# A change to a kernel

A Trainium2 kernel in raw Bass. Each change is traced through the code before it is run; then its result is given, and at the end why.

## The inputs

From the reference program:

~~~python
kernel_name = 'mk_gnn_resnorm_d1_gnn_r8_cb563f'
_drawn_inputs = setup_inputs
def setup_inputs(seed: int=0):
    np.random.seed(seed)
    _w = jnp.asarray
    def _rec_inputs():
        import jax
        import jax.numpy as jnp
        _gk = jax.random.key(seed)
        x = -0.0008691 + 1 * jax.random.normal(jax.random.fold_in(_gk, 1), (12500, 128), jnp.float32)
        _s = jax.random.randint(jax.random.fold_in(_gk, 2), (100000,), 0, 12500, jnp.int32)
        _d = jax.random.randint(jax.random.fold_in(_gk, 3), (100000,), 0, 12500, jnp.int32)
        _loop = jnp.arange(12500, dtype=jnp.int32)
        src = jnp.concatenate([_s, _d, _loop])
        dst = jnp.concatenate([_d, _s, _loop])
        _o = jnp.argsort(dst, stable=True)
        src = src[_o]
        dst = dst[_o]
        return (x, src, dst)
    x, src, dst = _rec_inputs()
    def _L0_gnn_setup():
        import jax, jax.numpy as jnp
        import numpy as np
        N_NODES = 1250
        N_EDGES = 80000
        D_IN = 128
        D_OUT = 128
        key = jax.random.key(seed)
        ks = jax.random.split(key, 8)
        x = jax.random.normal(ks[0], (N_NODES, D_IN), dtype=jnp.float32)
        edge_index = jax.random.randint(ks[1], (2, N_EDGES), 0, N_NODES, dtype=jnp.int64)
        batch = jnp.zeros((N_NODES,), dtype=jnp.int64)
        s_in = 1.0 / np.sqrt(D_IN)
        s_out = 1.0 / np.sqrt(D_OUT)
        W_lin = jax.random.uniform(ks[2], (D_OUT, D_IN), jnp.float32, -s_in, s_in)
        b_lin = jax.random.uniform(ks[3], (D_OUT,), jnp.float32, -s_in, s_in)
        W_gate = jax.random.uniform(ks[4], (1, D_IN), jnp.float32, -s_in, s_in)
        b_gate = jax.random.uniform(ks[5], (1,), jnp.float32, -s_in, s_in)
        W_out = jax.random.uniform(ks[6], (D_OUT, D_OUT), jnp.float32, -s_out, s_out)
        b_out = jax.random.uniform(ks[7], (D_OUT,), jnp.float32, -s_out, s_out)
        return {'x': x, 'edge_index': edge_index, 'batch': batch, 'W_lin': W_lin, 'b_lin': b_lin, 'W_gate': W_gate, 'b_gate': b_gate, 'W_out': W_out, 'b_out': b_out}
    _L0_gnn_all = _L0_gnn_setup()
    _L0_gnn_in = {k: v for k, v in _L0_gnn_all.items() if k in ('W_lin', 'b_lin', 'W_gate', 'b_gate', 'W_out', 'b_out')}
    del _L0_gnn_all
    return {'x': x, 'src': src, 'dst': dst, 'L0_gnn_W_lin': _L0_gnn_in['W_lin'], 'L0_gnn_b_lin': _L0_gnn_in['b_lin'], 'L0_gnn_W_gate': _L0_gnn_in['W_gate'], 'L0_gnn_b_gate': _L0_gnn_in['b_gate'], 'L0_gnn_W_out': _L0_gnn_in['W_out'], 'L0_gnn_b_out': _L0_gnn_in['b_out']}
def setup_inputs(seed=0):
    import zlib
    import numpy as np
    out = dict(_drawn_inputs(seed))
    spreads = {}
    factors = {}
    for name, (base, spread) in spreads.items():
        noise = np.random.default_rng([zlib.crc32(name.encode()), seed]).standard_normal(out[name].shape)
        drawn = base * np.exp(spread * noise) if base else spread * noise
        out[name] = jnp.asarray(drawn.astype(out[name].dtype))
    for name, factor in factors.items():
        out[name] = (out[name] * factor).astype(out[name].dtype)
    return out
~~~

## The kernel

This version passes the check below. Parts that the changes do not touch are left out, as marked.

~~~python
import numpy as np
import concourse.bass as bass
from concourse import mybir
from contextlib import ExitStack
F32 = mybir.dt.float32
BF16 = mybir.dt.bfloat16
I32 = mybir.dt.int32
ALU = mybir.AluOpType
ACT = mybir.ActivationFunctionType
AX = mybir.AxisListType
ENGINE = mybir.EngineType
P = 128
NODES, FEAT, EDGES = 12500, 128, 212500
BLOCKS = -(-NODES // P)
LAST_ROWS = NODES - (BLOCKS - 1) * P
DST_BITS, ROW_BITS, PLACE_BITS = 14, 14, 7
KEY_BASE = 0x40000000
DST_MASK, ROW_MASK, PLACE_MASK, BLOCK_MASK = (1 << DST_BITS) - 1, (1 << ROW_BITS) - 1, P - 1, 127
LAST_KEY = KEY_BASE | (BLOCKS * P - 1) << DST_BITS
LOG_COLS, LOG_ROWS = 7, 7
LOG_BIG = LOG_COLS + LOG_ROWS
LOG_KEYS = LOG_BIG + 3
BCOLS = 1 << LOG_COLS
SHORT = [(k, s) for k in range(1, LOG_COLS) for s in reversed(range(k))]
SETS = 2
BIG = (5, 8)
PARTS = (((0, 2), (2, 5)), ((0, 4), (4, 8)))
JOINT = (2, 4)
LAGS = (4, 2)
COLS = tuple(n * BCOLS for n in BIG)
KEYS = tuple(P * n for n in COLS)
KEY_AT = (1, 2 + KEYS[0])
MAIN_COLS = (639, 1021)
REST_ROWS = (0, 20)
EDGE_AT = (0, P * MAIN_COLS[0])
KEY_COLS = tuple(main + (rest > 0) for main, rest in zip(MAIN_COLS, REST_ROWS))
TAIL_ROWS = 17
T = 40
SET_TILES = (639, 1022)
TILES = sum(SET_TILES)
SET_CHUNKS = tuple(-(-n // T) for n in SET_TILES)
FIRST_CHUNK = (0, SET_CHUNKS[0])
CHUNKS = sum(SET_CHUNKS)
SET_SLOTS = tuple(n + BLOCKS - 1 for n in SET_TILES)
SET_ROUNDS = tuple(-(-n // T) for n in SET_SLOTS)
FIRST_ROUND = (0, SET_ROUNDS[0])
ROUNDS = sum(SET_ROUNDS)
RING = 5
WINDOW = 4
BATCH = 4
NB = T // BATCH
PLACES_AT = 5
WIDTH = FEAT + 1
ROW = FEAT + 2
NODE_ROWS, NODE_COLS = 125, 100
SORT_ROUNDS = 13
SORT_AHEAD = 104
PREPS = 3
ROW_SETS = 5
BLANKS = 7
SPILLS = ((0, 40), (40, 80), (80, BLOCKS))
TURN = 3
X_PARTS = 10
BIAS_PARTS = 3
BATCHES = [(at, min(TURN, NODE_COLS - at)) for at in range(0, NODE_COLS, TURN)]
NEG = -1.0e30
FAR = 1.0e6
TINY = 1e-16
GB = 7
GROUPS = BLOCKS // GB
Z = 4
FINAL = ((0, 56), (56, BLOCKS))
def check_shapes():
    assert NODE_ROWS * NODE_COLS == NODES and EDGES % P and sum(P * m + r for m, r in zip(MAIN_COLS, REST_ROWS)) == EDGES
    assert (WINDOW - 1) * T >= BLOCKS - 1 and NODES < BLOCKS * P and RING == WINDOW + 1
    for h in range(SETS):
        assert KEY_COLS[h] <= COLS[h] and SET_TILES[h] * P >= P * MAIN_COLS[h] + REST_ROWS[h] and SET_TILES[h] < BIG[h] * BCOLS
        assert batches_upto(FIRST_ROUND[h] + SET_ROUNDS[h]) * BATCH - batches_upto(FIRST_ROUND[h]) * BATCH - SET_SLOTS[h] < 2
    assert SET_SLOTS[0] % BATCH == 0 and FIRST_CHUNK[1] * T * P <= KEYS[0] and TAIL_ROWS * P > SET_CHUNKS[1] * T * P - KEYS[1] + 1
    for n, (lo, hi) in enumerate(SPILLS):
        assert (SET_CHUNKS[0] + 1 + n) * T - SET_TILES[0] >= hi or hi == BLOCKS
        assert n == 0 or lo >= n * T
    assert FINAL[0][1] % GB == 0 and FINAL[0][1] <= (SET_ROUNDS[1] - 1) * T - SET_TILES[1] - 1
    assert BLOCKS % GB == 0 and GROUPS % 2 == 0 and all(batches_of(r) % 2 == 0 for r in range(ROUNDS))
def set_of_round(r):
    h = int(r >= FIRST_ROUND[1])
    return h, r - FIRST_ROUND[h]
def chunk_of(r):
    h, n = set_of_round(r)
    return FIRST_CHUNK[h] + n if n < SET_CHUNKS[h] else None
def set_of_chunk(c):
    h = int(c >= FIRST_CHUNK[1])
    return h, c - FIRST_CHUNK[h]
def prepared_in(r):
    if r + 2 < FIRST_CHUNK[1] + PREPS:
        return r + 2
    h, n = set_of_round(r)
    c = FIRST_CHUNK[h] + n + PREPS
    return c if h == 1 and c < CHUNKS else None
def prepared_upto(r):
    return 2 + sum(prepared_in(q) is not None for q in range(r))
def chunks_upto(r):
    return sum(chunk_of(q) is not None for q in range(r))
def tiles_of(c):
    h, n = set_of_chunk(c)
    return min(T, SET_TILES[h] - n * T)
def batches_of(r):
    h, n = set_of_round(r)
    return -(-min(T, SET_SLOTS[h] - n * T) // BATCH)
def batches_upto(r):
    return sum(batches_of(q) for q in range(r))
def slots_upto(r):
    return batches_upto(r) * BATCH
def last_use(c):
    h, n = set_of_chunk(c)
    slot = min(n * T + T - 1 + BLOCKS - 1, SET_SLOTS[h] - 1)
    return batches_upto(FIRST_ROUND[h] + slot // T) + (slot % T) // BATCH + 1
def steps_before():
    to_cols, to_rows = {}, {}
    steps = len(SHORT)
    for k in range(LOG_COLS, LOG_KEYS + 1):
        steps += 1 + max(0, k - LOG_BIG)
        to_cols[k] = steps
        steps += min(k - LOG_COLS, LOG_ROWS)
        to_rows[k] = steps
        steps += LOG_COLS
    return to_cols, to_rows, steps
def by_turns(h, steps, lag):
    order = []
    for n in range(len(steps) + lag):
        if n < len(steps):
            order.append((h, 0) + steps[n])
        if n >= lag:
            order.append((h, 1) + steps[n - lag])
    return order
def kinds(k, *lengths):
    return [(k, kind, n) for kind, length in lengths for n in range(length)]
def stretches(h):
    def turned(k):
        return kinds(k, ("turned", min(k - LOG_COLS, LOG_ROWS)), ("back", 1))
    here = kinds(LOG_COLS, ("signs", 1), ("rows", LOG_COLS))
    for k in range(LOG_COLS + 1, LOG_KEYS + 1):
        here += kinds(k, ("signs", 1))
        for step in kinds(k, ("big", max(0, k - LOG_BIG))):
# ... lines 145 to 159 left out
def sort_orders():
    short = [(1, g) + step for step in kinds(0, ("short", len(SHORT))) for g in range(2)]
    ahead = [(0, g) + step for step in kinds(0, ("short", len(SHORT))) for g in range(2)]
    ahead += [step for steps in stretches(0) for step in steps]
    late = short + [step for steps in stretches(1) for step in steps]
    return ahead, late
def sort_slice(late, r, j):
    if r >= SORT_ROUNDS:
        return []
    parts, left = SORT_ROUNDS * NB, len(late) - SORT_AHEAD
    n = r * NB + j
    return late[SORT_AHEAD + n * left // parts:SORT_AHEAD + (n + 1) * left // parts]
def turnings(steps):
    return [step for step in steps if step[3] in ("forth", "back")]
def as_float(bits):
    return float(np.array([bits], np.uint32).view(np.float32)[0])
def graph_attention(nc, x, src, dst, w_lin, b_lin, w_gate, b_gate, w_out, b_out, out):
    check_shapes()
    with ExitStack() as ctx:
        def sb(name, shape, dt=F32):
            return ctx.enter_context(nc.sbuf_tensor(name, shape, dt))
        def sem(name):
            return ctx.enter_context(nc.semaphore(name))
        table = nc.dram_tensor("node_table", (NODES, ROW), F32).ap()
        skeys = nc.dram_tensor("sorted_keys", (KEY_AT[1] + KEYS[1] + TAIL_ROWS * P,), I32).ap()
        kept_sums = nc.dram_tensor("kept_sums", (P, BLOCKS * ROW), F32).ap()
# ... lines 186 to 197 left out
        def early_sb(width, rows=P):
            start = early_at + sum(early.values())
            early[start] = width
            assert start + width <= RING * T * ROW
            return ring[0:rows, start:start + width]
# ... lines 203 to 230 left out
        prev_place_i, block_i = sb("prev_place_i", [T, 1], I32), sb("block_i", [T, 2], I32)
        dst_f, tile_ends = sb("dst_f", [T, P]), [sb(f"tile_ends{k}", [T, 2]) for k in range(PREPS)]
        row_f = [sb(f"row_f{k}", [T, P]) for k in range(ROW_SETS)]
        drop_x = [sb(f"drop_x{k}", [T, P]) for k in range(WINDOW)]
        prev_place = [sb(f"prev_place{k}", [T, 1]) for k in range(PREPS)]
        ends = sb("ends", [T, 2, WINDOW])
        ended = sb("ended", [T, WINDOW, T])
# ... lines 238 to 246 left out
        pe_at = [sb(f"pe_at{k}", [1, T], I32) for k in range(2)]
        pen = [sb(f"pen{k}", [T, 2, P]) for k in range(PREPS)]
        pen_tile = [sb(f"pen_tile{k}", [T, P]) for k in range(PREPS)]
        goes_on = [sb(f"goes_on{k}", [T, 1]) for k in range(PREPS)]
        gather_at = [sb(f"gather_at{k}", [P, T], I32) for k in range(PREPS)]
        drops = [sb(f"drops{k}", [P, T]) for k in range(2)]
        tile_pen = [sb(f"tile_pen{k}", [1, T]) for k in range(PREPS)]
        run_max, run_max2, seg_max = sb("run_max", [T, P]), sb("run_max2", [T, P]), sb("seg_max", [T, P])
        carry = sb("carry", [1, T + 1])
# ... lines 256 to 260 left out
        def group_in(buf, at):
            return buf[:, at:at + GB * FEAT].rearrange("p (c f) -> p c f", f=FEAT)
# ... lines 263 to 288 left out
        bank = [ctx.enter_context(nc.psum_tensor(f"bank{k}", [P, 512], F32)) for k in range(8)]
# ... lines 290 to 297 left out
        def tile_ps(slot):
            return bank[slot // 2][:, (slot % 2) * 256:(slot % 2) * 256 + ROW]
# ... lines 300 to 313 left out
        ends_ready, ended_summed, slots_placed = sem("ends_ready"), sem("ended_summed"), sem("slots_placed")
        rows_chosen, places_ready, drops_chosen, drops_ready = sem("rows_chosen"), sem("places_ready"), sem("drops_chosen"), sem("drops_ready")
        k3_loaded = sem("k3_loaded")
        k3_used = sem("k3_used")
# ... lines 318 to 320 left out
        gates_turned, run_max_done, tile_max_turned, carry_done, carry_turned = (
            sem("gates_turned"), sem("run_max_done"), sem("tile_max_turned"), sem("carry_done"), sem("carry_turned"))
        expo_done, expo_turned, weights_ready, rows_weighed = sem("expo_done"), sem("expo_turned"), sem("weights_ready"), sem("rows_weighed")
        spread_done, tiles_summed, sums_added = sem("spread_done"), sem("tiles_summed"), sem("sums_added")
        tail_in = [sem(f"tail_in{k}") for k in range(1 + RING)]
# ... lines 326 to 330 left out
        to_cols, to_rows, all_steps = steps_before()
        first_order, late_order = sort_orders()
        def cols_of(h, g):
            return slice(PARTS[h][g][0] * BCOLS, PARTS[h][g][1] * BCOLS)
        def turn_count(k, kind):
            return 2 * (k - LOG_COLS - 1) + (1 if kind == "forth" else 2)
        def table_upto(n):
            return min(len(BATCHES), 8 + n)
        def tail_banks(g):
            for k, blocks in enumerate((slice(0, 4), slice(4, GB))):
                many = blocks.stop - blocks.start
                yield end_bank[2 * (g % 2) + k][:, 0:many * FEAT].rearrange("p (c f) -> p c f", f=FEAT), blocks
        block = ctx.enter_context(nc.Block())
        def group_of(a, g, parts):
# ... lines 345 to 350 left out
        def _(sp):
            def load_edges(into, edges, h, loaded):
                main = slice(EDGE_AT[h], EDGE_AT[h] + P * MAIN_COLS[h])
                sp.dma_start(into[:, 0:MAIN_COLS[h]], edges[main].rearrange("(p n) -> p n", n=MAIN_COLS[h])).then_inc(loaded, 16)
                if REST_ROWS[h]:
                    sp.dma_start(into[0:REST_ROWS[h], MAIN_COLS[h]:], edges[main.stop:main.stop + REST_ROWS[h]].rearrange("(p n) -> p n", n=1)).then_inc(loaded, 16)
# ... lines 357 to 375 left out
            def store_keys(h, g):
                sp.wait_ge(steps_done[h][g], all_steps)
                lo, hi = PARTS[h][g]
                sp.dma_start(skeys[KEY_AT[h] + lo * P * BCOLS:KEY_AT[h] + hi * P * BCOLS].rearrange("(b p c) -> p b c", p=P, c=BCOLS),
                             rows[h][1][:, cols_of(h, g)].bitcast(I32).rearrange("p (b c) -> p b c", c=BCOLS)).then_inc(part_stored[h][g], 16)
# ... lines 381 to 393 left out
            for g in range(3):
                load_x(g, tail_in[0])
            for c in range(1, FIRST_CHUNK[1]):
                load_chunk(c)
            for g in range(2):
                store_keys(1, g)
            for g in range(2):
                sp.wait_ge(part_stored[1][g], 16)
            for c in range(FIRST_CHUNK[1], FIRST_CHUNK[1] + 4):
                load_chunk(c)
            for n, (lo, hi) in enumerate(SPILLS):
                sp.wait_ge(sums_added, slots_upto(SET_CHUNKS[0] + n + 1) + 2 * BATCH)
                sp.dma_start(kept_sums[:, lo * ROW:hi * ROW], sums[:, lo * ROW:hi * ROW]).then_inc(sums_kept[n], 16)
            for c in range(FIRST_CHUNK[1] + 4, CHUNKS):
                load_chunk(c)
            for n in range(len(SPILLS)):
# ... lines 410 to 426 left out
        def _(pool):
# ... lines 428 to 456 left out
            for c in range(CHUNKS):
# ... lines 458 to 460 left out
                for t in range(tiles_of(c)):
                    pool.indirect_dma_start(out=chunk_rows[c % RING][:, t, :], out_offset=None, in_=table[:, :],
                                            in_offset=bass.IndirectOffsetOnAxis(ap=gather_at[c % PREPS][:, t:t + 1], axis=0)
                                            ).then_inc(rows_gathered[c % RING], 16)
            for g in range(GROUPS):
# ... lines 466 to 477 left out
        def _(act):
# ... lines 479 to 497 left out
            def keep_rows(b):
                at, n = BATCHES[b]
                act.wait_ge(nodes_mixed, b + 1)
                act.activation(node_rows[:, at:at + n, 1:ROW],
                               bank[2 + b % 2][0:NODE_ROWS, 0:n * WIDTH].rearrange("p (n f) -> p n f", f=WIDTH), ACT.Copy).then_inc(rows_kept, 1)
            def build_table(b):
                if b == 0:
                    copy_nodes(0)
                if b + 1 < len(BATCHES):
                    copy_nodes(b + 1)
                keep_rows(b)
            def copy_turned(h, g, k, kind, n):
                act.wait_ge(turned[h][g], turn_count(k, kind))
                cols = cols_of(h, g)
                into = (turns if kind == "forth" else rows)[h][0]
                act.activation(into[:, cols], turn_bank[g][:, 0:cols.stop - cols.start], ACT.Copy).then_inc(turn_copied[h][g], 1)
            for b in range(table_upto(0)):
                build_table(b)
            for n, step in enumerate(turnings(first_order)):
                if n == len(turnings(first_order)) - 1:
                    act.wait_ge(first_dst_turned, 1)
                    act.activation(gather_at[0][:, :], prep_ps, ACT.Copy).then_inc(first_dst_copied, 1)
                copy_turned(*step)
                for b in range(table_upto(n), table_upto(n + 1)):
                    build_table(b)
                if table_upto(n) == len(BATCHES) and table_upto(n - 1) < len(BATCHES):
                    act.wait_ge(blank_loaded, 16)
                    act.activation(blank_row[:, 1:WIDTH], blank_row[:, 1:WIDTH], ACT.Copy, scale=TINY).then_inc(blank_row_ready, 1)
                    act.wait_ge(blank_row_ready, 2)
                    blank_from = n + 1
                if table_upto(n) == len(BATCHES) and blank_from <= n < blank_from + BLANKS:
                    many = BLOCKS // BLANKS
                    at = (n - blank_from) * many * ROW
                    act.activation(sums[:, at:at + many * ROW].rearrange("p (b w) -> p b w", w=ROW),
                                   blank_row[:, :].unsqueeze(1).to_broadcast([P, many, ROW]), ACT.Copy).then_inc(sums_blank, 1)
            def copy_prep(c):
                act.wait_ge(prep_turned, c + 1)
                if c > 0:
                    act.activation(gather_at[c % PREPS][:, :], prep_ps, ACT.Copy)
                act.activation(tile_pen[c % PREPS][:, :], tile_pen_ps, ACT.Copy)
                act.drain().then_inc(prep_copied, 1)
            def keep_drops(r):
                act.wait_ge(drops_chosen, r + 1)
                if r >= 2:
                    act.wait_ge(sums_added, slots_upto(r - 1) + 2 * BATCH)
                act.activation(drops[r % 2][:, :], drop_ps, ACT.Exp).then_inc(drops_ready, 1)
            def keep_ends(c):
                act.activation(chunk_rows[c % RING][:, :, ROW - 1], max_ps, ACT.Copy).then_inc(ends_kept, 1)
            def weigh_batch(c, b):
                for t in range(b * BATCH, (b + 1) * BATCH):
                    row = chunk_rows[c % RING][:, t, 0:WIDTH]
                    last = act.activation(row, row, ACT.Copy, scale=weights[c % 2][:, t:t + 1])
                last.then_inc(rows_weighed, 1)
            def clear_sums(n):
                lo, hi = SPILLS[n]
                act.wait_ge(sums_kept[n], 16)
                act.wait_ge(columns_kept, n + 1)
                act.activation(sums[:, lo * ROW:hi * ROW], ones[:, 0:1].to_broadcast([P, (hi - lo) * ROW]), ACT.Copy, scale=0.0).then_inc(sums_zeroed, 1)
            def share_sets(n):
                lo, hi = FINAL[n]
                act.wait_ge(maxes_ready, n + 1)
                act.activation(kept_scale[:, lo:hi], kept_scale[:, lo:hi], ACT.Exp)
                act.activation(fresh_scale[:, lo:hi], fresh_scale[:, lo:hi], ACT.Exp).then_inc(shares_ready, 1)
            copy_prep(0)
            copy_prep(1)
            for step in turnings(late_order[:SORT_AHEAD]):
                copy_turned(*step)
            for r in range(ROUNDS):
                c = chunk_of(r)
                many = -(-tiles_of(c) // BATCH) if c is not None else 0
                if c is not None:
                    act.wait_ge(expo_turned, c + 1)
                    act.activation(weights[c % 2][:, :], expo_ps, ACT.Exp).then_inc(weights_ready, 1)
                    keep_ends(c)
                keep_drops(r)
                if c is not None:
                    act.wait_ge(weights_ready, c + 1)
                for b in range(min(6, many)):
                    weigh_batch(c, b)
                for j in range(NB):
                    if 6 <= 5 + j < many:
                        weigh_batch(c, 5 + j)
                    if j == PLACES_AT - 2 and prepared_in(r) is not None:
                        copy_prep(prepared_in(r))
                    for step in turnings(sort_slice(late_order, r, j)):
                        copy_turned(*step)
                if r == ROUNDS - 1:
                    share_sets(0)
                if r == FIRST_ROUND[1] - 1:
                    clear_sums(0)
                if r == FIRST_ROUND[1]:
                    clear_sums(1)
                    clear_sums(2)
            share_sets(1)
            act.activation(warm[:, :], eps_col[:, :], ACT.Sqrt)
            def take_root(g):
                act.wait_ge(var_ready, g + 1)
                act.activation(std[g % 2][:, :], mean_var[g % 2][:, :, 1], ACT.Sqrt, bias=eps_col[:, 0:1]).then_inc(std_ready, 1)
            def normalise(g):
                act.wait_ge(norm_ready, g + 1)
                for c in range(GB):
                    act.activation(x_at[g][:, c, :], mixed[g % Z][:, c, :], ACT.Identity,
                                   scale=inv_std[g % 2][:, c:c + 1], bias=shift[g % 2][:, c:c + 1])
                act.drain().then_inc(out_ready, 1)
            take_root(0)
            for g in range(GROUPS):
                if g + 1 < GROUPS:
                    take_root(g + 1)
                normalise(g)
        @block.tensor
        def _(pe):
# ... lines 609 to 639 left out
            def build_table(b):
# ... lines 641 to 648 left out
                mix_nodes(b)
            def turn(h, g, k, kind, n):
                if kind == "forth":
                    from_ = rows[h][max(0, k - LOG_BIG) % 2]
                    pe.wait_ge(steps_done[h][g], to_cols[k])
                else:
                    from_ = turns[h][min(k - LOG_COLS, LOG_ROWS) % 2]
                    pe.wait_ge(steps_done[h][g], to_rows[k])
                cols = cols_of(h, g)
                for q in range(0, cols.stop - cols.start, P):
                    last = pe.transpose(turn_bank[g][:, q:q + P], from_[:, cols.start + q:cols.start + q + P], ident[:, :])
                last.then_inc(turned[h][g], 1)
            for b in range(table_upto(0)):
                build_table(b)
            for n, step in enumerate(turnings(first_order)):
                if n == len(turnings(first_order)) - 1:
                    pe.wait_ge(first_dst_ready, 1)
                    pe.nop(nofuse=True)
                    pe.transpose(prep_ps, dst_f[:, :], ident[0:T, 0:T]).then_inc(first_dst_turned, 1)
                turn(*step)
                for b in range(table_upto(n), table_upto(n + 1)):
                    build_table(b)
            assert table_upto(len(turnings(first_order))) == len(BATCHES)
            pe.wait_ge(rows_kept, len(BATCHES))
            def turn_prep(c, rounds):
                pe.wait_ge(prep_done, c + 1)
                pe.wait_ge(*((prep_copied, c) if c > 0 else (first_dst_copied, 1)))
                if rounds:
                    pe.wait_ge(drops_ready, rounds)
                pe.nop(nofuse=True)
                if c > 0:
                    pe.transpose(prep_ps, dst_f[:, :], ident[0:T, 0:T])
                pe.transpose(tile_pen_ps, pen_tile[c % PREPS][:, P - 1:P], ident[0:T, 0:T]).then_inc(prep_turned, 1)
            def sum_ended(r):
                pe.wait_ge(ends_ready, r + 1)
                if r > 0:
                    pe.wait_ge(places_ready, r)
                pe.nop(nofuse=True)
                for k in range(WINDOW):
                    last = pe.matmul(ended_ps, lhsT=ones[0:T, :], rhs=ended[:, k, :], start=k == 0, stop=k == WINDOW - 1)
                last.then_inc(ended_summed, 1)
            def turn_softmax(r):
                c = chunk_of(r)
                pe.wait_ge(rows_gathered[c % RING], 16 * sum(tiles_of(d) for d in range(c % RING, c + 1, RING)))
                pe.nop(nofuse=True)
                pe.transpose(gate_rows, chunk_rows[c % RING][:, :, ROW - 1], ident[:, :]).then_inc(gates_turned, 1)
                pe.wait_ge(run_max_done, c + 1)
                pe.nop(nofuse=True)
                pe.transpose(tile_max_ps, run_max[:, P - 1:P], ident[0:T, 0:T]).then_inc(tile_max_turned, 1)
                pe.wait_ge(carry_done, c + 1)
                pe.nop(nofuse=True)
                pe.transpose(carry_ps, carry[0:1, 0:T], ident[0:1, 0:1]).then_inc(carry_turned, 1)
                pe.wait_ge(prep_copied, prepared_upto(r))
                if r > 0:
                    pe.wait_ge(drops_ready, r)
                    pe.nop(nofuse=True)
                pe.wait_ge(expo_done, c + 1)
                pe.nop(nofuse=True)
                pe.transpose(expo_ps, expo[:, :], ident[0:T, 0:T])
                pe.transpose(max_ps, end_max[:, :], ident[0:T, 0:T]).then_inc(expo_turned, 1)
            def choose_rows(r):
                pe.wait_ge(slots_placed, r + 1)
                pe.nop(nofuse=True)
                h, n = set_of_round(r)
                for m in range(n - WINDOW + 1, n + 1):
                    last = pe.matmul(rows_ps, lhsT=row_f[(FIRST_CHUNK[h] + m) % ROW_SETS][:, :], rhs=chosen[r % 2][:, m % WINDOW, :],
                                     start=m == n - WINDOW + 1, stop=m == n)
                last.then_inc(rows_chosen, 1)
            def choose_drops(r):
                if chunk_of(r) is not None:
                    pe.wait_ge(ends_kept, chunk_of(r) + 1)
                pe.wait_ge(prep_copied, prepared_upto(r))
                if r > 0:
                    pe.wait_ge(drops_ready, r)
                pe.nop(nofuse=True)
                for k in range(WINDOW):
                    last = pe.matmul(drop_ps, lhsT=drop_x[k][:, :], rhs=first_slots[r % 2][:, k, :], start=k == 0, stop=k == WINDOW - 1)
                last.then_inc(drops_chosen, 1)
            def weighed_for(r, b):
                whole = sum(-(-tiles_of(c) // BATCH) for c in range(chunks_upto(r)))
                return whole + (min(b + 1, -(-tiles_of(chunk_of(r)) // BATCH)) if chunk_of(r) is not None else 0)
            def sum_slots(r):
                for b in range(batches_of(r)):
                    pe.wait_ge(spread_done, batches_upto(r) + b + 1)
                    pe.wait_ge(rows_weighed, weighed_for(r, b))
                    pe.wait_ge(sums_added, slots_upto(r) + (b + 1) * BATCH)
                    if b % 2 == 0:
                        pe.nop(nofuse=True)
                        got = nc.values_load_multi_w_load_instructions(
                            pe_at[r % 2][0:1, b * BATCH:(b + 2) * BATCH], engines=[ENGINE.PE], min_val=0,
                            max_val=(RING * T - 1) * ROW, skip_runtime_bounds_check_because="a tile's place in the ring")[1]
                    for u in range(BATCH):
                        slot = (b % 2) * BATCH + u
                        last = pe.matmul(tile_ps(slot), lhsT=spread[:, slot, :], rhs=ring[:, bass.ds(got[slot], ROW)],
                                         start=True, stop=True)
                    last.then_inc(tiles_summed, 1)
                    if chunk_of(r) is None and r + 1 < ROUNDS:
                        if b == 1:
                            sum_ended(r + 1)
                        if b == 3:
                            choose_rows(r + 1)
                    if b == PLACES_AT and prepared_in(r) is not None:
                        turn_prep(prepared_in(r), r + 1)
                    if b >= 2:
                        for step in turnings(sort_slice(late_order, r, b - 2)):
                            turn(*step)
                for j in range(batches_of(r) - 2, NB):
                    for step in turnings(sort_slice(late_order, r, j)):
                        turn(*step)
            turn_prep(0, 0)
            sum_ended(0)
            choose_rows(0)
            turn_prep(1, 0)
            for step in turnings(late_order[:SORT_AHEAD]):
                turn(*step)
            for r in range(ROUNDS):
                if chunk_of(r) is not None:
                    sum_ended(r + 1)
                    turn_softmax(r)
                choose_drops(r)
                if chunk_of(r) is not None:
                    choose_rows(r + 1)
                sum_slots(r)
            pe.wait_ge(places_ready, ROUNDS)
            pe.wait_ge(drops_ready, ROUNDS)
            for g in range(GROUPS):
                pe.wait_ge(tail_in[x_load[g]], 16 * loads_in[x_load[g]])
                pe.wait_ge(kept_scaled, g + 1)
                if g >= 2:
                    pe.wait_ge(resid_ready, g - 1)
                pe.nop(nofuse=True)
                for ps, blocks in tail_banks(g):
                    pe.matmul(ps, lhsT=ident[:, :], rhs=x_at[g][:, blocks, :], start=True, stop=False)
                    last = pe.matmul(ps, lhsT=ident[:, :], rhs=kept_at[g][:, blocks, 1:WIDTH], start=False, stop=True)
                last.then_inc(x_mixed, 1)
        def sign_of(k, n):
            return 1 if k == LOG_KEYS or n >> (k - LOG_BIG) & 1 else -1
        def flip_of(k, n):
            return sign_of(k, n) if k == LOG_BIG else sign_of(k, n) * sign_of(k - 1, n)
        @block.vector
        def _(dve):
            dve.memset(zero_key[:, :], 0).then_inc(zero_ready, 1)
            dve.memset(pad_keys[:, :], as_float(LAST_KEY)).then_inc(zero_ready, 1)
            for h in range(SETS):
                dve.memset(rows[h][0], as_float(LAST_KEY))
            dve.memset(ones[:, :], 1.0)
            dve.memset(eps_col[:, :], 1e-5)
            dve.memset(blank_row[:, WIDTH:ROW], 0.0)
            dve.memset(blank_row[:, 0:1], TINY).then_inc(blank_row_ready, 1)
            dve.memset(carry[:, :], NEG)
            dve.wait_ge(iotas_ready, 1)
            dve.tensor_copy(iota_row[:, :], iota_i[:, :])
            dve.tensor_copy(part_idx[:, :], part_idx_i[:, :])
# ... lines 802 to 817 left out
            def set_places():
                for m in range(WINDOW):
                    for k in range(WINDOW):
                        dve.tensor_scalar(window_at[:, m, k:k + 1], part_idx[0:T, :], float((k - m + WINDOW - 1) % WINDOW * T), None, ALU.add)
# ... lines 822 to 828 left out
            def build_keys(h):
# ... lines 830 to 837 left out
                dve.drain()
            def prepare(c, chosen_rounds):
                k3c, par = k3, c % PREPS
                h, n = set_of_chunk(c)
                dve.wait_ge(k3_loaded, 48 * (c + 1))
                own = k3c[:, 1, :]
                dve.tensor_scalar(node_i[:, :, :], k3c[:, :, :], DST_BITS, None, ALU.logical_shift_right)
                if c > 0:
                    dve.tensor_scalar(dst_r[:, :], own, DST_MASK, None, ALU.bitwise_and)
                dve.tensor_scalar(row_r[:, :], own, DST_BITS, ROW_MASK, ALU.logical_shift_right, ALU.bitwise_and)
                dve.tensor_scalar(prev_place_i[:, :], k3c[:, 0, 0:1], DST_BITS, PLACE_MASK, ALU.logical_shift_right, ALU.bitwise_and)
                dve.tensor_scalar(block_i[:, :], k3c[:, :, :].rearrange("p a b -> p (a b)")[:, 0:2 * P:2 * P - 1], DST_BITS + PLACE_BITS, BLOCK_MASK, ALU.logical_shift_right, ALU.bitwise_and)
                dve.drain().then_inc(k3_used, 1)
                if c > 0:
                    dve.wait_ge(prep_turned, c)
                if chosen_rounds:
                    dve.wait_ge(rows_chosen, chosen_rounds)
                dve.tensor_copy(node_f[:, :, :], node_i[:, :, :])
                if c > 0:
                    dve.tensor_copy(dst_f[:, :], dst_r[:, :])
                dve.tensor_copy(row_f[c % ROW_SETS][:, :], row_r[:, :])
                dve.tensor_copy(prev_place[par][:, :], prev_place_i[:, :])
                dve.tensor_scalar(tile_ends[par][:, :], block_i[:, :], part_idx[0:T, 0:1], float(n * T), ALU.add, ALU.add)
                dve.drain()
                dve.tensor_scalar(pen_tile[par][:, :], node_f[:, 1, :], node_f[:, 0, 0:1], NEG, ALU.not_equal, ALU.mult)
                dve.tensor_tensor(pen[par][:, :, :], node_f[:, 1:2, :].to_broadcast([T, 2, P]), node_f[:, 0:3:2, :], ALU.not_equal)
                dve.drain()
                dve.tensor_scalar(pen[par][:, :, :], pen[par][:, :, :], NEG, None, ALU.mult)
                dve.tensor_scalar(goes_on[par][:, :], pen_tile[par][:, 0:1], 0.0, None, ALU.is_equal)
                dve.drain().then_inc(prep_done, 1)
# ... lines 868 to 873 left out
            def find_ended(r):
# ... lines 875 to 878 left out
                here = ends[:, :, n % WINDOW]
                if chunk_of(r) is None:
                    dve.memset(here, FAR)
                else:
                    dve.tensor_copy(here, tile_ends[chunk_of(r) % PREPS][:, :])
                dve.drain()
                if r > 0:
# ... lines 886 to 890 left out
                dve.scalar_tensor_tensor(ended[:, :, :], ends[:, 1, :].unsqueeze(2).to_broadcast([T, WINDOW, T]), float(-n * T),
                                         iota_row[0:T, 0:T].unsqueeze(1).to_broadcast([T, WINDOW, T]), ALU.add, ALU.is_lt).then_inc(ends_ready, 1)
            def place_slots(r):
                h, n = set_of_round(r)
                first = (FIRST_CHUNK[h] + n - (WINDOW - 1)) % RING * T
                dve.wait_ge(ended_summed, r + 1)
                if r >= 1:
                    dve.wait_ge(rows_chosen, r)
                at = ended_ps
                dve.tensor_tensor(chosen[r % 2][:, :, :], at[0:T, :].unsqueeze(1).to_broadcast([T, WINDOW, T]),
                                  window_at[:, n % WINDOW, :].unsqueeze(2).to_broadcast([T, WINDOW, T]), ALU.is_equal)
                dve.scalar_tensor_tensor(slot_rows[r % 2][:, :], at, float(-P), base_rows[:, :], ALU.mult, ALU.add)
                dve.scalar_tensor_tensor(dve_at[r % 2][:, :], at[0:1, :], float(-ROW), base_cols[:, :], ALU.mult, ALU.add)
                dve.tensor_scalar(place[:, :], at[0:1, :], float(first), None, ALU.add)
                dve.tensor_scalar(wraps[:, :], at[0:1, :], float(first), float(RING * T), ALU.add, ALU.is_ge)
                dve.drain().then_inc(slots_placed, 1)
                dve.scalar_tensor_tensor(slot_cols[:, :], wraps[:, :], float(-RING * T), place[:, :], ALU.mult, ALU.add)
                dve.drain()
                dve.tensor_scalar(pe_at[r % 2][:, :], slot_cols[:, :], float(ROW), None, ALU.mult)
            def find_places(r):
                dve.wait_ge(rows_chosen, r + 1)
                dve.tensor_tensor(places[r % 2][:, :], rows_ps, slot_rows[r % 2][:, :], ALU.subtract)
                dve.drain().then_inc(places_ready, 1)
            done = [[0, 0], [0, 0]]
            def after_last(h, g):
                if done[h][g]:
                    dve.wait_ge(steps_done[h][g], done[h][g])
            def step_ends(h, g, ins):
                ins.then_inc(steps_done[h][g], 1)
                done[h][g] += 1
            def exchange_mirrored(h, g, a, b, k):
                va, vb = (v[:, cols_of(h, g)].rearrange("p (a t j) -> p a t j", t=2, j=1 << (k - 1)) for v in (a, b))
                dve.tensor_tensor(vb[:, :, 0, :], va[:, :, 0, :], va[:, :, 1, ::-1], ALU.min)
                return dve.tensor_tensor(vb[:, :, 1, :], va[:, :, 0, ::-1], va[:, :, 1, :], ALU.max)
            def exchange(a, b, cols, span):
                va, vb = (v[:, cols].rearrange("p (a t j) -> p a t j", t=2, j=span) for v in (a, b))
                dve.tensor_tensor(vb[:, :, 0, :], va[:, :, 0, :], va[:, :, 1, :], ALU.min)
                return dve.tensor_tensor(vb[:, :, 1, :], va[:, :, 0, :], va[:, :, 1, :], ALU.max)
            def exchange_blocks(a, b, lo, hi, apart):
# ... lines 930 to 933 left out
                if mates:
                    near, far = slice(whole * BCOLS, (whole + mates) * BCOLS), slice((whole + apart) * BCOLS, hi * BCOLS)
                    dve.tensor_tensor(b[:, near], a[:, near], a[:, far], ALU.min)
                    ins = dve.tensor_tensor(b[:, far], a[:, near], a[:, far], ALU.max)
                alone = slice((whole + mates) * BCOLS, min(hi, whole + apart) * BCOLS)
                if alone.stop > alone.start:
                    ins = dve.tensor_copy(b[:, alone], a[:, alone])
                return ins
            def set_signs(h, g, k):
# ... lines 943 to 946 left out
                return dve.tensor_tensor(into, from_, block_signs[:, k - LOG_BIG, lo:hi].unsqueeze(2).to_broadcast([P, hi - lo, BCOLS]), ALU.mult)
            def sort_step(h, g, k, kind, n):
                if kind in ("forth", "back"):
                    return
                after_last(h, g)
                a, b = (turns if kind == "turned" else rows)[h][n % 2], (turns if kind == "turned" else rows)[h][1 - n % 2]
                if kind == "short":
                    top, s = SHORT[n]
                    ins = exchange_mirrored(h, g, a, b, top) if s == top - 1 else exchange(a, b, cols_of(h, g), 1 << s)
                elif kind == "signs":
                    ins = set_signs(h, g, k)
                elif kind == "big":
                    apart = 1 << k - LOG_BIG - 1 - n
                    if apart >= JOINT[h]:
                        after_last(h, 1)
                        step_ends(h, 0, exchange_blocks(a, b, 0, BIG[h], apart))
                        step_ends(h, 1, dve.drain())
                        return
                    ins = exchange_blocks(a, b, *PARTS[h][g], apart)
                elif kind == "turned":
                    if n == 0:
                        dve.wait_ge(turn_copied[h][g], turn_count(k, "forth"))
                    ins = exchange(a, b, cols_of(h, g), 1 << min(k - LOG_COLS, LOG_ROWS) - 1 - n)
                else:
                    if n == 0 and k > LOG_COLS:
                        dve.wait_ge(turn_copied[h][g], turn_count(k, "back"))
                    ins = exchange_mirrored(h, g, a, b, k) if k == LOG_COLS and n == 0 else exchange(a, b, cols_of(h, g), 1 << LOG_COLS - 1 - n)
                step_ends(h, g, ins)
            waits_for_turn = {(0, 0, LOG_COLS + 1, "turned", 0): set_windows, (0, 1, LOG_COLS + 1, "turned", 0): set_places,
# ... lines 976 to 978 left out
            for n, step in enumerate(first_order):
                if n == 8:
                    build_keys(1)
                if n == len(first_order) - 4:
                    prepare(0, 0)
                    find_ended(0)
                if done[0][0] == all_steps and done[0][1] < all_steps and not first_read:
                    read_first_dst()
                    first_read = True
                if step in waits_for_turn:
                    waits_for_turn[step]()
                sort_step(*step)
            assert done[0] == [all_steps, all_steps]
            place_slots(0)
            prepare(1, 1)
            dve.wait_ge(sums_blank, BLANKS)
            dve.drain().then_inc(sums_added, 2 * BATCH)
            def softmax(c):
                par = c % PREPS
                h, n = set_of_chunk(c)
                r = FIRST_ROUND[h] + n
                dve.wait_ge(gates_turned, c + 1)
                dve.tensor_tensor_scan(run_max[:, :], pen[par][:, 0, :], gate_rows, NEG, ALU.add, ALU.max)
                dve.drain().then_inc(run_max_done, 1)
                dve.wait_ge(prep_copied, c + 1)
                dve.wait_ge(tile_max_turned, c + 1)
                dve.tensor_tensor_scan(carry[0:1, 1:T + 1], tile_pen[par][:, :], tile_max_ps, carry[0:1, 0:1], ALU.add, ALU.max)
                dve.drain().then_inc(carry_done, 1)
                dve.wait_ge(carry_turned, c + 1)
                dve.tensor_copy(carry_col[:, :], carry_ps)
                dve.tensor_copy(carry[0:1, 0:1], carry[0:1, T:T + 1])
                dve.drain()
                dve.scalar_tensor_tensor(run_max2[:, :], pen_tile[par][:, :], carry_col[:, 0:1], run_max[:, :], ALU.add, ALU.max)
                dve.drain()
                dve.tensor_tensor_scan(seg_max[:, ::-1], pen[par][:, 1, ::-1], run_max2[:, ::-1], NEG, ALU.add, ALU.max)
                dve.drain()
                dve.tensor_tensor(expo[:, :], gate_rows, seg_max[:, :], ALU.subtract)
                dve.scalar_tensor_tensor(drop[:, :], carry_col[:, :], seg_max[:, 0:1], goes_on[par][:, :], ALU.subtract, ALU.mult)
                dve.drain()
                dve.scalar_tensor_tensor(end_max[:, :], pen[par][:, 1, :], NEG, seg_max[:, :], ALU.is_equal, ALU.mult)
                if r >= 1:
                    dve.wait_ge(drops_chosen, r)
                dve.tensor_scalar(drop_x[n % WINDOW][:, :], iota_row[0:T, :], prev_place[par][:, 0:1], drop[:, 0:1], ALU.is_equal, ALU.mult)
                dve.drain().then_inc(expo_done, 1)
            def slot_values(r, b):
                got = nc.values_load_multi_w_load_instructions(
                    dve_at[r % 2][0:1, b * BATCH:(b + 2) * BATCH], engines=[ENGINE.DVE],
                    min_val=0, max_val=(BLOCKS - 1) * ROW, skip_runtime_bounds_check_because="a block times the width")[1]
                return {b * BATCH + k: got[k] for k in range(2 * BATCH)}
            def spread_slot(r, t, slot):
                return dve.tensor_scalar(spread[:, slot, :], iota_row[:, :], places[r % 2][:, t:t + 1], None, ALU.is_equal)
            def add_slot(r, t, slot, at_col):
                here = sums[:, bass.ds(at_col, ROW)]
                dve.wait_ge(sums_added, slots_upto(r) + t + 2 * BATCH)
                dve.scalar_tensor_tensor(here, here, drops[r % 2][:, t:t + 1], tile_ps(slot), ALU.mult, ALU.add).then_inc(sums_added, 1)
            def spread_batch(r, b, at, adds=None):
                if b % 2 == 0:
                    dve.nop(nofuse=True)
                    at.update({(r, t): value for t, value in slot_values(r, b).items()})
                if adds:
                    dve.wait_ge(tiles_summed, batches_upto(adds[0]) + adds[1] + 1)
                for u in range(BATCH):
                    ins = spread_slot(r, b * BATCH + u, (b % 2) * BATCH + u)
                    if u == BATCH - 1:
                        ins.then_inc(spread_done, 1)
                    if adds:
                        t = adds[1] * BATCH + u
                        add_slot(adds[0], t, (adds[1] % 2) * BATCH + u, at[adds[0], t])
            def add_batch(r, b, at):
                dve.wait_ge(tiles_summed, batches_upto(r) + b + 1)
                for u in range(BATCH):
                    t = b * BATCH + u
                    add_slot(r, t, (b % 2) * BATCH + u, at[r, t])
# ... lines 1052 to 1079 left out
                dve.reciprocal(inv_den[:, cols], kept_den[:, cols])
                dve.drain()
                dve.tensor_tensor(fresh_scale[:, cols], fresh_scale[:, cols], inv_den[:, cols], ALU.mult)
                dve.tensor_tensor(kept_scale[:, cols], kept_scale[:, cols], inv_den[:, cols], ALU.mult)
                dve.drain().then_inc(dens_ready, 1)
            def join(g):
                dve.wait_ge(pooled_ready, g + 1)
                dve.wait_ge(x_mixed, g + 1)
                for ps, blocks in tail_banks(g):
                    here = mixed[g % Z][:, blocks, :]
                    dve.tensor_tensor(here, here, ps, ALU.add)
                dve.drain().then_inc(resid_ready, 1)
            def measure(g):
                for c in range(GB):
                    dve.bn_stats(stats[:, c, :], mixed[g % Z][:, c, :])
                dve.drain()
                for c in range(GB):
                    dve.bn_aggr(mean_var[g % 2][:, c, :], stats[:, c, :])
                dve.drain().then_inc(var_ready, 1)
            def scale_and_shift(g):
                dve.wait_ge(std_ready, g + 1)
                if g >= 2:
                    dve.wait_ge(out_ready, g - 1)
                dve.reciprocal(inv_std[g % 2][:, :], std[g % 2][:, :])
                dve.drain()
                dve.scalar_tensor_tensor(shift[g % 2][:, :], mean_var[g % 2][:, :, 0], -1.0, inv_std[g % 2][:, :], ALU.mult, ALU.mult)
                dve.drain().then_inc(norm_ready, 1)
            find_places(0)
            at = {}
            for b in range(2):
                spread_batch(0, b, at)
            for step in late_order[:SORT_AHEAD]:
                sort_step(*step)
            for r in range(ROUNDS):
                end = batches_of(r)
                if r + 1 < ROUNDS:
                    find_ended(r + 1)
                if chunk_of(r) is not None:
                    softmax(chunk_of(r))
                if chunk_of(r) is not None:
                    place_slots(r + 1)
                    dve.wait_ge(weights_ready, chunk_of(r) + 1)
                dve.wait_ge(drops_ready, r + 1)
                if 0 <= r - FIRST_ROUND[1] < len(SPILLS):
                    dve.wait_ge(sums_zeroed, r - FIRST_ROUND[1] + 1)
                if r == ROUNDS - 1:
                    dve.wait_ge(sums_added, slots_upto(r) + 2 * BATCH)
                    compare_maxes(0)
                for b in range(2, max(end, PLACES_AT + 1)):
                    if b < end:
                        spread_batch(r, b, at, (r, b - 2))
                    if b == 3 and chunk_of(r) is None and r + 1 < ROUNDS:
                        place_slots(r + 1)
                    if b == PLACES_AT and r + 1 < ROUNDS:
                        find_places(r + 1)
                    if b == PLACES_AT and prepared_in(r) is not None:
                        prepare(prepared_in(r), r + 2)
                    for step in sort_slice(late_order, r, b - 2):
                        sort_step(*step)
                    if r == ROUNDS - 1 and b == 3:
                        join_shares(0)
                for b in range(2):
                    if r + 1 < ROUNDS:
                        spread_batch(r + 1, b, at, (r, end - 2 + b))
                    else:
                        add_batch(r, end - 2 + b, at)
                    for step in sort_slice(late_order, r, NB - 2 + b):
                        sort_step(*step)
                if 0 <= r - SET_CHUNKS[0] < len(SPILLS):
                    keep_columns(r - SET_CHUNKS[0])
            assert done[1] == [all_steps, all_steps]
            dve.drain()
            compare_maxes(1)
            join(0)
            measure(0)
            join_shares(1)
            for g in range(1, GROUPS):
                join(g)
                scale_and_shift(g - 1)
                measure(g)
            scale_and_shift(GROUPS - 1)
_INS = ['x', 'src', 'dst', 'L0_gnn_W_lin', 'L0_gnn_b_lin', 'L0_gnn_W_gate', 'L0_gnn_b_gate', 'L0_gnn_W_out', 'L0_gnn_b_out']
def kernel(**inputs):
# ... lines 1163 to 1166 left out
    for name in _INS:
        a = np.ascontiguousarray(inputs[name])
        arrays[f"in_{name}"] = a
        args.append(nc.dram_tensor(f"in_{name}", a.shape, mybir.dt.from_np(a.dtype), kind="ExternalInput").ap())
    out = nc.dram_tensor("out_0", (NODES, FEAT), F32, kind="ExternalOutput").ap()
# ... lines 1172 to 1175 left out
~~~

## The check

Each version is built for the chip and then run in the instruction-level simulator with its race detector on. The run must end, and the outputs must be finite and agree with the reference within bounds. A version can fail by a data race, a semaphore race, a deadlock, NaN or inf, wrong values, a read of memory that it has not written, or a refusal by the build. The simulator fills memory that was never written with NaN and refuses most reads of bytes that still belong to an earlier tile.

## Change 1, to the kernel above

~~~diff
--- before.py
+++ after.py
@@ -54,7 +54,8 @@
 ROW = FEAT + 2
 NODE_ROWS, NODE_COLS = 125, 100
 SORT_ROUNDS = 13
-SORT_AHEAD = 104
+SORT_AHEAD = 64
+FIRST_AHEAD = 24
 PREPS = 3
 ROW_SETS = 5
 BLANKS = 7
@@ -92,13 +93,13 @@
     h = int(c >= FIRST_CHUNK[1])
     return h, c - FIRST_CHUNK[h]
 def prepared_in(r):
-    if r + 2 < FIRST_CHUNK[1] + PREPS:
-        return r + 2
+    if r + PREPS < FIRST_CHUNK[1] + PREPS:
+        return r + PREPS
     h, n = set_of_round(r)
     c = FIRST_CHUNK[h] + n + PREPS
     return c if h == 1 and c < CHUNKS else None
 def prepared_upto(r):
-    return 2 + sum(prepared_in(q) is not None for q in range(r))
+    return PREPS + sum(prepared_in(q) is not None for q in range(r))
 def chunks_upto(r):
     return sum(chunk_of(q) is not None for q in range(r))
 def tiles_of(c):
@@ -560,7 +561,10 @@
                 act.activation(fresh_scale[:, lo:hi], fresh_scale[:, lo:hi], ACT.Exp).then_inc(shares_ready, 1)
             copy_prep(0)
             copy_prep(1)
-            for step in turnings(late_order[:SORT_AHEAD]):
+            for step in turnings(late_order[:FIRST_AHEAD]):
+                copy_turned(*step)
+            copy_prep(2)
+            for step in turnings(late_order[FIRST_AHEAD:SORT_AHEAD]):
                 copy_turned(*step)
             for r in range(ROUNDS):
                 c = chunk_of(r)
@@ -569,10 +573,10 @@
                     act.wait_ge(expo_turned, c + 1)
                     act.activation(weights[c % 2][:, :], expo_ps, ACT.Exp).then_inc(weights_ready, 1)
                     keep_ends(c)
+                    act.wait_ge(weights_ready, c + 1)
+                    weigh_batch(c, 0)
                 keep_drops(r)
-                if c is not None:
-                    act.wait_ge(weights_ready, c + 1)
-                for b in range(min(6, many)):
+                for b in range(1, min(6, many)):
                     weigh_batch(c, b)
                 for j in range(NB):
                     if 6 <= 5 + j < many:
@@ -690,6 +694,7 @@
             def turn_softmax(r):
                 c = chunk_of(r)
                 pe.wait_ge(rows_gathered[c % RING], 16 * sum(tiles_of(d) for d in range(c % RING, c + 1, RING)))
+                pe.wait_ge(places_ready, r + 1)
                 pe.nop(nofuse=True)
                 pe.transpose(gate_rows, chunk_rows[c % RING][:, :, ROW - 1], ident[:, :]).then_inc(gates_turned, 1)
                 pe.wait_ge(run_max_done, c + 1)
@@ -742,7 +747,7 @@
                         last = pe.matmul(tile_ps(slot), lhsT=spread[:, slot, :], rhs=ring[:, bass.ds(got[slot], ROW)],
                                          start=True, stop=True)
                     last.then_inc(tiles_summed, 1)
-                    if chunk_of(r) is None and r + 1 < ROUNDS:
+                    if r + 1 < ROUNDS:
                         if b == 1:
                             sum_ended(r + 1)
                         if b == 3:
@@ -759,15 +764,15 @@
             sum_ended(0)
             choose_rows(0)
             turn_prep(1, 0)
-            for step in turnings(late_order[:SORT_AHEAD]):
+            for step in turnings(late_order[:FIRST_AHEAD]):
+                turn(*step)
+            turn_prep(2, 0)
+            for step in turnings(late_order[FIRST_AHEAD:SORT_AHEAD]):
                 turn(*step)
             for r in range(ROUNDS):
                 if chunk_of(r) is not None:
-                    sum_ended(r + 1)
                     turn_softmax(r)
                 choose_drops(r)
-                if chunk_of(r) is not None:
-                    choose_rows(r + 1)
                 sum_slots(r)
             pe.wait_ge(places_ready, ROUNDS)
             pe.wait_ge(drops_ready, ROUNDS)
@@ -1108,7 +1113,10 @@
             at = {}
             for b in range(2):
                 spread_batch(0, b, at)
-            for step in late_order[:SORT_AHEAD]:
+            for step in late_order[:FIRST_AHEAD]:
+                sort_step(*step)
+            prepare(2, 1)
+            for step in late_order[FIRST_AHEAD:SORT_AHEAD]:
                 sort_step(*step)
             for r in range(ROUNDS):
                 end = batches_of(r)
@@ -1117,7 +1125,6 @@
                 if chunk_of(r) is not None:
                     softmax(chunk_of(r))
                 if chunk_of(r) is not None:
-                    place_slots(r + 1)
                     dve.wait_ge(weights_ready, chunk_of(r) + 1)
                 dve.wait_ge(drops_ready, r + 1)
                 if 0 <= r - FIRST_ROUND[1] < len(SPILLS):
@@ -1128,7 +1135,7 @@
                 for b in range(2, max(end, PLACES_AT + 1)):
                     if b < end:
                         spread_batch(r, b, at, (r, b - 2))
-                    if b == 3 and chunk_of(r) is None and r + 1 < ROUNDS:
+                    if b == 3 and r + 1 < ROUNDS:
                         place_slots(r + 1)
                     if b == PLACES_AT and r + 1 < ROUNDS:
                         find_places(r + 1)
~~~

### Trace

1. The hunks in order.
   - Constants: `SORT_AHEAD` 104 to 64, new `FIRST_AHEAD = 24`.
   - `prepared_in`, `prepared_upto`: chunks are prepared three rounds ahead. Touches every PREPS buffer, `row_f`, `prep_turned`, `prep_copied`.
   - ACT prologue: `copy_prep(2)` between two parts of the ahead turns.
   - ACT round: `weigh_batch(c, 0)` and its `weights_ready` wait move before `keep_drops`.
   - `turn_softmax`: adds a `places_ready >= r + 1` wait.
   - `sum_slots`: `sum_ended(r + 1)` at b == 1 and `choose_rows(r + 1)` at b == 3 in every round. Their early calls go.
   - PE prologue: `turn_prep(2, 0)`.
   - DVE prologue: `prepare(2, 1)`.
   - DVE round: `place_slots(r + 1)` always at b == 3.

2. Counts. SET_CHUNKS = (16, 26), and SET_SLOTS = (736, 1119) gives 19 and 28 rounds. `prepared_in(r)` gives 3..18 for r = 0..15, None for 16..18, then 19 at r = 19, up to 41 at r = 41. `prepared_upto` is 3 at r = 0, 19 at r = 16..19, 20 at r = 20. ACT has copied exactly 0, 1, 2 before round 0, so `prep_copied >= 3` is reachable. `turn_prep(3)` waits for `prep_copied` 3, and no chunk is skipped or repeated.

3. Does chunk r + 3 overwrite chunk r while it is live? Both use index r % 3. `softmax(r)` reads `pen`, `pen_tile`, `goes_on`, `prev_place` earlier on DVE and drains, and `tile_ends` of r was read in round r - 1. PE's read of `pen_tile` is covered by `prep_turned >= c`. ACT overwrites `tile_pen` and `gather_at` only after `prep_turned` c + 1, which follows `prep_done` c + 1 and PE's `rows_gathered` wait for chunk r. Thus both the DVE reader and the gather are finished.

4. Does `row_f`, five deep, suffice? Round 0 prepares chunk 3 into slot 3. `choose_rows(1)` reads m = -2..1, slots 3, 4, 0, 1, but `prepare(3, 2)` waits `rows_chosen >= 2`, so that matmul is over; `choose_rows(2)` reads 4, 0, 1, 2. Round 15 puts chunk 18 into slot 3, holding chunk 13. Its last reader is `choose_rows(16)`, and the wait is `rows_chosen >= 17`. `prepare(2, 1)` writes slot 2, read as m = -3 by `choose_rows(0)`, and waits for 1. Round 19 places chunk 19 in slot 4, whose chunk 14 was last read in round 17.

5. Prologue deadlock? SHORT has 21 entries, so the first 42 late steps are short and `late_order[:24]` has no turning. DVE does 24 steps, then waits for `k3_loaded` 144, `prep_turned` 2 and `rows_chosen` 1. PE has issued `choose_rows(0)` and `turn_prep(1, 0)` by then. PE then waits for `prep_done` 3 and `prep_copied` 2; ACT waits for `prep_turned` 3. Steps 24:64 follow in one order on all three engines. The chain moves forward.

6. Is set 1 sorted in time? `sort_slice` divides everything after 64 over rounds 0..12. Chunk 16 is now prepared in round 13 at b == 5, needing SP's `store_keys(1, g)`. DVE's last late step is in round 12, j = 9, so SP does not wait on round 13. SP's load of chunk 20 sits behind the spills, whose last needs `slots_upto(19) + 8`, reached before round 20.

7. Steady handshake in chunk round r. PE b = 1 needs `spread_done` for batch 1 and `sums_added` at `slots_upto(r) + 8`, both from round r - 1. `sum_ended(r + 1)` needs `ends_ready` r + 2, from `find_ended` at the round's start, and `places_ready` r + 1, from the previous round. DVE at b = 3 spreads batch 3, adds batch 1, then waits `ended_summed` r + 2. PE at b = 3 finishes its matmuls and waits for `slots_placed` r + 2. DVE at b = 5 waits for `rows_chosen` r + 2. Each wait names something already ahead in the other queue. Sort slice 0 turns follow b = 2 and slice 1 turns follow `choose_rows`, matching DVE. Every chunk round has 10 batches; round 18 has 4, so b = 3 exists there too.

8. Removed order before `turn_softmax`: the old `sum_ended(r + 1)` carried `ends_ready` r + 2 and `places_ready` r + 1. The latter protects DVE's `rows_ps` read from a same-bank PE write, which the Trainium skill calls a collision; the new line restores it. `ends_ready` protected `ended`, now waited at b == 1. Does `choose_drops(r)` need it for `first_slots[r % 2]`? The writer is in no printed line. Non-chunk rounds run `choose_drops(r)` with only `ends_ready` r + 1 behind it, and that remains in chunk rounds through the previous round's `sum_ended(r)`.

9. PSUM at the new sites; the bank map is unprinted. At b == 1 PE has passed `expo_done`, after all DVE reads of `gate_rows`, `tile_max_ps`, `carry_ps`. It has also waited for `rows_weighed` of batch 1, which ACT issues after reading `expo_ps`, `max_ps` and `drop_ps`. At b == 3 `slots_placed` covers the reads of `ended_ps`. No other-engine reader of these tensors remains open, whatever the banks. `turn_prep(2, 0)` waits for `prep_copied` 2, closing ACT's reads.

10. ACT's early batch 0: `weights_ready` c + 1 is still waited on first; it writes columns 0:129 while `keep_ends` writes column 129. The order of `rows_weighed` increments stays, batch 0 then 1. Chunk 41 has 22 tiles, 6 batches, all counted.

11. `pe_at[(r + 1) % 2]` is rewritten at b == 3 after `ended_summed` r + 2, later than PE's loads of round r - 1. The new value is drained by `find_places(r + 1)`, and PE sees `places_ready` r + 2 or a later `spread_done` before loading. `dve_at` and `slot_rows` are used only after that drain.

12. Chunk 2's gather can now start before round 0. Ring columns also carry the early buffers, and `early_at`, the pool's waits and `load_chunk` are left out. From printed lines, `prep_copied` 3 would follow ACT's table work, the whole set 0 sort and the blanking of `sums`; whether a set 0 key store could still be reading ring bytes is not visible. No printed line shows a fault.

13. Weighing: counts, buffer lives and handshakes close. The riskiest new access is the write of `row_f` three chunks ahead, closed by `dve.wait_ge(rows_chosen, chosen_rounds)`; beside it stands the gate transpose, closed by the new `places_ready` wait. The remaining doubt is the unprinted ring overlap. The forecast is a pass.

Verdict before the run: it passes the check (chance of passing: 83 in 100).

### Result

The version passed the check. It also gave the right result on a Trainium2 chip.

## Why change 1 passed

A near version failed with a data race:

~~~text
PsumBankConflict: PSUM bank conflict (core 0): DVE READ(bank5) and the earlier PE WRITE(bank5) both use PSUM bank 5, partitions 0-31, and nothing orders them: the earlier instruction is PE instruction #1588 and engine DVE is only synchronized with PE instructions through #1587.
Prior Instruction I-15523 :  PE Matmult out=[dt.float32@bank5_set:[[512, 40], [1, 128]]] in=[dt.float32@ident_set:[[128, 128], [1, 128]], dt.float32@ring_set+5329:[[26000, 128], [130, 40]]] start_tensor_calc=True stop_tensor_calc=True is_transpose=True tile_size=(128, 64) tile_position=(0, 0)  update:S[gates_turned]++1
[cut]
~~~

From that version to this one:

~~~diff
--- before.py
+++ after.py
@@ -695,4 +695,5 @@
                 c = chunk_of(r)
                 pe.wait_ge(rows_gathered[c % RING], 16 * sum(tiles_of(d) for d in range(c % RING, c + 1, RING)))
+                pe.wait_ge(places_ready, r + 1)
                 pe.nop(nofuse=True)
                 pe.transpose(gate_rows, chunk_rows[c % RING][:, :, ROW - 1], ident[:, :]).then_inc(gates_turned, 1)
~~~

The most fragile place is the step from round 18 to round 19. Round 18 has only 4 batches, so DVE issues its last spread at b == 3, while `find_places(19)`, which reads `rows_ps`, comes later at `PLACES_AT` = 5. PE can therefore finish `sum_slots(18)`, including `choose_rows(19)`, before that read. In ten-batch rounds the later `spread_done` waits already order the read.

The kernel before the change had `sum_ended(r + 1)` ahead of `turn_softmax(r)`, with its `pe.wait_ge(places_ready, r)`, which is 20 here. The change moves that call to b == 1, and `pe.wait_ge(places_ready, r + 1)` puts the wait back: `find_places(19)` drains and makes it 20.

Without the line, the message shows the `gates_turned` transpose, PE #1588, writing bank 5 against a DVE read. Its operand `ring_set+5329` is 40 × 130 + 129, ring place 1, and chunk 16 has 16 % 5 = 1. DVE being synchronized through #1587 fits the last matmul of `choose_rows(19)`. The message does not name the read; `rows_ps` in `find_places(19)` is likely. The rule is in the message and in the Trainium skill's PSUM page: two engines on one bank and quadrant must be ordered.

The trace in hindsight. The forecast was right. Step 8 decided it: it saw that the removed call carried the `places_ready` wait guarding the `rows_ps` read, and that the new line restores it. It did not locate the short round 18, where the wait is needed.

Step 4 is false in "whose chunk 14 was last read in round 17": `choose_rows(20)` has m = -2..1 and reads `row_f` slot (16 - 2) % 5 = 4. It is issued in round 19, and `prepare(19, 21)` waits for `rows_chosen` 21, which closes it.

Step 11 is false in saying that `slot_rows` is used only after the drain of `find_places(r + 1)`: `find_places` reads `slot_rows` before its own drain. The earlier `dve.drain().then_inc(slots_placed, 1)` in `place_slots` closes that read.

Steps 8 (writer of `first_slots`), 9 (bank map) and 12 (ring overlap) touch left-out lines. The pass settles the ring doubt for the simulator; the chip run gave the right result.

To carry over. When a PE call that carries a wait is moved later, check each PSUM write it used to precede, above all after a round too short for later batch waits to cover DVE's last read of that bank.
